# A change to a kernel

A Trainium2 kernel in raw Bass. Each change is traced through the code before it is run; then its result is given, and at the end why.

## The kernel

This version passes the check below. Parts that the changes do not touch are left out, as marked.

~~~python
import itertools
from contextlib import ExitStack
import concourse.bass as bass
from concourse import mybir
ALU = mybir.AluOpType
ACT = mybir.ActivationFunctionType
F32 = mybir.dt.float32
F16 = mybir.dt.float16
BF16 = mybir.dt.bfloat16
I32 = mybir.dt.int32
AX = mybir.AxisListType
P = 128
TOK = 256
SUB = TOK // P
TRIPLES = [(1, 2, 3), (1, 4, 5), (1, 7, 6), (2, 4, 6), (2, 5, 7), (3, 4, 7), (3, 6, 5)]
GAM = (1, -1, 1, 1)
TAU = (-1, 1, -1, -1)
G2 = (-1, 1)
# ... lines 19 to 37 left out
def plan():
    e = octonion_signs()
    part, q, pr, r = {}, {}, {}, {}
    for K in range(4):
# ... lines 42 to 65 left out
    for K in range(4):
        for h in range(2):
            total = {}
            def add(w, f, i):
                for j, s in w:
                    total[j, i] = total.get((j, i), 0) + s * f
# ... lines 72 to 85 left out
def down_plan():
    e = octonion_signs()
    corr = {}
    for h in range(2):
        for v in range(2):
            for K in range(4):
                for p in range(4):
# ... lines 93 to 95 left out
                    if given != e[K + 4 * h][p + 4 * v]:
                        assert (h, v, p) not in corr
                        corr[h, v, p] = (K, weight((j + 4 * (h ^ v), 8 * e[K + 4 * h][p + 4 * v])))
            assert sorted(corr[h, v, p][0] for p in range(4)) == [0, 1, 2, 3]
    return corr
def build(nc, x, cond, cond_w, w_gate, w_up, w_down, out, count):
    NB, C, D = x.shape
    NQ = w_gate.shape[1]
    NT = NB * C // TOK
    BPT = TOK // C
    assert D == 8 * P and 2 * C == P and w_gate.shape == w_up.shape == w_down.shape == (P, NQ, 8, P)
    CHUNKS = [(K, w) for w in range(NQ) for K in range(4)]
    NC = len(CHUNKS)
# ... lines 109 to 114 stand in the diff
    Y_AFTER = {1: 0, 2: 1, 4: 2, 5: 3}
    NORM_AFTER = 7
    Y_AT_FIRST = {(1, 1): 0, (2, 1): 1, (3, 0): 2, (3, 1): 3}
    NORM_AT_FIRST = (4, 1)
    TERN_AFTER = {1: (1, 1), 3: (0, 2), 5: (1, 2)}
# ... lines 120 to 128 left out
    wq, wpr, wr = plan()
    corr = down_plan()
    def both(j, a, b):
        return weight((j, a), (j + 4, b))
    order = [both(j, 1, 1) for j in range(4)] + [both(j, 1, -1) for j in range(4)]
    order += [both(j, -1, -1) for j in range(1, 4)] + [both(j, -1, 1) for j in range(1, 4)]
    order += [weight((1, 1), (4, 1)), weight((6, 1), (7, 1)), weight((1, -1), (4, 1)), weight((6, 1), (7, -1))]
    order += [weight((4, 1)), weight((7, 1)), weight((4, -1))]
    slots = {w: n for n, w in enumerate(order)}
    assert set(slots) == {w[0] for w in [*wr.values(), *wpr.values()]} | set(wq.values())
    NSLOT = len(slots)
    NBUILD = 8
    xr = x.rearrange("b c t -> (b c) t")
    outr = out.rearrange("b c t -> (b c) t")
    with ExitStack() as ctx:
        def sb(name, shape, dt):
# ... lines 145 to 151 stand in the diff
        y_f = sb("y_f", [P, NOP, TOK], F32)
        y_sq = sb("y_sq", [P, 8, TOK], BF16)
        h_op = sb("h_op", [P, NC, 2, 2, TOK], F16)
        z_op = sb("z_op", [P, NR, 2, 4, TOK], F16)
        h_f = sb("h_f", [P, NC, 2, TOK], F32)
        h_pairs = sb("h_pairs", [P, 2, 2, TOK], F32)
        z_f = sb("z_f", [P, 4, TOK], F32)
        x_in = sb("x_in", [P, SUB, D], F32)
        o_sb = sb("o_sb", [P, SUB, D], F32)
        cond_bd = sb("cond_bd", [P, SUB, P], F32)
# ... lines 162 to 170 stand in the diff
        idx_sb = sb("idx_sb", [1, NB], I32)
        small = sb("small", [P, 64], F32)
        ps = ctx.enter_context(nc.psum_tensor("ps", [P, 8, 512], F32))
        h_op_f32 = h_op[:].rearrange("p a b c t -> p (a b c t)").bitcast(F32)
        z_op_f16 = z_op[:].rearrange("p a b c t -> p (a b c t)")
        raw_n = 8 * P
        def of_window(ap, n):
            return ap[:, n * raw_n:(n + 1) * raw_n].rearrange("p (j o) -> p j o", j=8)
        raw = [[of_window(h_op_f32, 2 * w + m) for w in range(NQ)] for m in range(2)]
        tern = [[of_window(z_op_f16, 2 * w + m) for w in range(NQ)] for m in range(2)]
        raw_down_at = z_op_f16[:, 2 * NQ * raw_n:].bitcast(F32)
        raw_down = [of_window(raw_down_at, w) for w in range(NQ)]
# ... lines 183 to 189 left out
        scale = [col(7), col(8), col(9)]
# ... lines 191 to 209 left out
        def gate_scale(T):
            return of_tile(T, 7)
        def up_scale(T):
            return of_tile(T, 8)
        def down_scale(T):
            return of_tile(T, 9)
        Q_BANK, Y_BANK = 6, 7
        def bank_r(s, m):
            return ps[:, 3 * s + m, :].rearrange("p (h t) -> p h t", h=2)
        def bank_pr(s):
            return ps[:, 3 * s + 2, :].rearrange("p (m t) -> p m t", m=2)
        bank_q = ps[:, Q_BANK, :].rearrange("p (m t) -> p m t", m=2)
# ... lines 222 to 227 stand in the diff
        bank_mix = ps[:, Y_BANK, :].rearrange("p (r o) -> p r o", r=4)
        def down_banks(s):
            return {"c0": ps[:, 3 * s, :].rearrange("p (k o) -> p k o", k=4),
                    "c1": ps[:, 3 * s + 1, :].rearrange("p (k o) -> p k o", k=4),
                    "u0": ps[:, 3 * s + 2, :].rearrange("p (r h o) -> p r h o", r=2, h=2),
                    "u1": ps[:, Q_BANK + s, :].rearrange("p (r h o) -> p r h o", r=2, h=2)}
        gate_loaded = [sem(f"gate_loaded_{w}") for w in range(NQ)]
        up_loaded = [sem(f"up_loaded_{w}") for w in range(NQ)]
# ... lines 236 to 239 left out
        residual_loaded = [sem(f"residual_loaded_{s}") for s in range(SUB)]
        out_stored = [sem(f"out_stored_{s}") for s in range(SUB)]
        ones_set = sem("ones_set")
        ident_set = sem("ident_set")
# ... lines 244 to 252 left out
        slots_built = [sem("gate_slots_built"), sem("up_slots_built")]
# ... lines 254 to 261 left out
        scales_set = sem("scales_set")
        y_hi_ready = sem("y_hi_ready")
        y_ready = sem("y_ready")
        q_done = sem("q_done")
        q_copied = sem("q_copied")
        pr_done = sem("pr_done")
        gate_done = sem("gate_done")
        up_done = sem("up_done")
        p_ready = sem("p_ready")
        g_ready = sem("g_ready")
# ... lines 272 to 277 stand in the diff
        pairs_ready = sem("pairs_ready")
        z_ready = sem("z_ready")
        pairs_ready_dve = sem("pairs_ready_dve")
        z_ready_dve = sem("z_ready_dve")
        z_hi_ready = sem("z_hi_ready")
        z_lo_ready = sem("z_lo_ready")
        down_c_done = sem("down_c_done")
        down_u_done = sem("down_u_done")
        ud_ready = sem("ud_ready")
# ... lines 287 to 289 left out
        o_mixed = sem("o_mixed")
        o_ready = sem("o_ready")
        NS = 10
        z_dve = h_f[:, NC - 4:NC, 1, :]
        def last_rounds(T):
# ... lines 295 to 303 stand in the diff
                    (slice(a, a + 1), signs[a]) for a in range(2)]
# ... lines 305 to 312 stand in the diff
            for r in range(4):
                r1, r0 = divmod(r, 2)
                terms = []
                for a in range(2):
                    first = 4 * (h ^ v) + 2 * a
                    sign = f[2 * a] * (1, parity(r1))[a]
                    other = parity(r0) if f[2 * a] == f[2 * a + 1] else -parity(r0)
                    terms += [(first, sign), (first + 1, sign * other)]
                mixes[h, v, r] = sorted(terms, key=lambda t: -t[1])
        MIXES = [(w, h, v) for w in range(NQ) for h, v in F_SIGN]
        assert len(MIXES) == len(MIX_AT)
        wd_last = ps[:, 0:2, :].rearrange("p k (r h o) -> p k r h o", r=2, h=2)
        def last_back(dve, r0):
            o = o_sb[:, 1, :].rearrange("p (h a b o) -> p h a b o", h=2, a=2, b=2)
            terms = wd_last[:, :, r0]
# ... lines 328 to 330 left out
            sign = parity(r0)
# ... lines 332 to 335 left out
        def back_to_outputs(eng, s, r0):
            o = o_sb[:, s, :].rearrange("p (h a b o) -> p h a b o", h=2, a=2, b=2)
            for h in range(2):
                for k0 in range(2):
# ... lines 340 to 342 left out
                    for k1, sign in k1_runs:
                        dst = o[:, h, k1, k0, :]
# ... lines 345 to 361 left out
        def _(sp):
# ... lines 363 to 370 left out
            def rows(T, s):
                return slice(T * TOK + s * P, T * TOK + (s + 1) * P)
            def load_residual(T, s):
                if T > 0:
                    sp.wait_ge(out_stored[s], 16 * T)
                sp.dma_start(o_sb[:, s, :], xr[rows(T, s), :]).then_inc(residual_loaded[s], 16)
            def store(T, s):
                sp.wait_ge(o_ready, SUB * T + s + 1)
                sp.dma_start(outr[rows(T, s), :], o_sb[:, s, :]).then_inc(out_stored[s], 16)
# ... lines 380 to 385 left out
            for w in range(NQ):
                sp.dma_start(raw[1][w], w_up[:, w]).then_inc(up_loaded[w], 16)
# ... lines 388 to 391 left out
            sp.wait_ge(down_c_ready, len(corr))
# ... lines 393 to 402 left out
            store(NT - 1, 0)
            for h in range(2):
                cols = slice(h * D // 2, (h + 1) * D // 2)
                sp.wait_ge(c_added, SUB * NT + h)
                sp.dma_start(outr[rows(NT - 1, 1), cols], o_sb[:, 1, cols]).then_inc(out_stored[1], 16)
            for s in range(SUB):
                sp.wait_ge(out_stored[s], 16 * (NT + s))
        @block.gpsimd
        def _(pool):
            pool.memset(ones[:], 1.0).then_inc(ones_set, 1)
            pool.memset(cond_bd[:], 0.0).then_inc(cond_zeroed, 1)
# ... lines 414 to 421 stand in the diff
                return pool.tensor_tensor(dst, a, b, ALU.add if sign > 0 else ALU.subtract)
            def sum_y(T):
                pool.wait_ge(y_copied, 4 * T + 4)
                if T > 0:
                    pool.wait_ge(y_ready, NY * T)
                for lo, hi in ((0, 1), (1, 2), (2, 4)):
                    signed_add(y_f[:, 8 + lo:8 + hi], y_f[:, lo:hi], y_f[:, 4 + lo:4 + hi], TAU[lo]
                               ).then_inc(y_summed, 1)
                pool.wait_ge(y_summed, 5 * T + 3)
                for b in range(2):
                    signed_add(y_f[:, 12 + b], y_f[:, 8 + 2 * b], y_f[:, 9 + 2 * b], T2[b]
                               ).then_inc(y_summed, 1)
            assert TAU[2] == TAU[3]
            def round_of_z(T, k):
                n = (NR - 1) * T + k
                pool.wait_ge(h_copied, NC * T + 4 * (k // 2) + 4)
                if n > 0:
                    pool.wait_ge(z_ready, n)
                pair_up(signed_add, k, h_pairs).then_inc(pairs_ready, 1)
                pool.wait_ge(pairs_ready, n + 1)
                if k > 0:
# ... lines 443 to 450 stand in the diff
                if T > 0:
                    for s in range(SUB):
                        back(pool, T - 1, s)
                if T == 0:
                    pool.wait_ge(slots_built[1], NQ * NBUILD)
# ... lines 456 to 468 left out
        def _(act):
            def copy_y(T, r):
# ... lines 471 to 473 left out
                act.activation(y_f[:, 2 * r:2 * r + 2, :], bank_y(T, r), ACT.Copy).then_inc(y_copied, 1)
# ... lines 475 to 477 left out
            def y_hi(T):
                act.wait_ge(scales_set, NS * T + 5)
                if T > 0:
                    act.wait_ge(pr_done, NC * T)
                    act.wait_ge(up_done, NC * T)
                for i, ops in enumerate(Y_PIECES):
                    if i == NY - 1:
                        act.wait_ge(y_summed, 5 * T + 5)
                    act.activation(y_op[:, ops, 0, :], y_f[:, ops], ACT.Copy, scale=y_up(T)
# ... lines 487 to 504 stand in the diff
                else:
                    act.wait_ge(z_ready, (NR - 1) * T + k + 1)
                if T == 0 and k % 2 == 0:
                    for m in range(2):
# ... lines 509 to 515 stand in the diff
                if (c, half) in Y_AT_FIRST:
                    copy_y(1, Y_AT_FIRST[c, half])
            def chunk(T, c):
                n, u, s = NC * T + c, NU * T + c // 2, c % 2
                if s == 0:
# ... lines 521 to 533 stand in the diff
                n = SUB * T + s
                act.wait_ge(down_u_done, n + 1)
                act.wait_ge(scales_set, NS * (T + 1))
                if T > 0:
                    act.wait_ge(wd_ready, n - 1)
                act.activation(ud_sb[:, s], down_banks(s)["u1"], ACT.Copy, scale=down_scale(T)).then_inc(ud_ready, 1)
            def mix_out(i):
                w, h, v = MIXES[i]
                act.wait_ge(down_mixed, i + 1)
                act.activation(down_u[:, w, v, :, h, :], bank_mix, ACT.Copy).then_inc(down_u_ready, 1)
            def sum_abs(n, src, size, dst):
                if n > 0:
                    act.wait_ge(abs_summed, n)
                act.activation(junk[:, 0:size], src, ACT.Abs, accum_out=dst).then_inc(abs_summed, 1)
# ... lines 548 to 550 left out
            for w in range(NQ):
                act.dma_start(raw[0][w], w_gate[:, w]).then_inc(gate_loaded[w], 16)
# ... lines 553 to 556 left out
            act.wait_ge(ones_set, 1)
# ... lines 558 to 569 left out
            for T in range(NT):
                for c in range(NC):
                    chunk(T, c)
                    if T == 0 and c in CORR_AFTER:
                        act.wait_ge(tern_ready[2], NQ)
                        i = per_chunk * CORR_AFTER.index(c)
                        for (h, v, p), (_, ((j, eight),)) in corr_list[i:i + per_chunk]:
                            act.activation(down_c[:, :, v, p, h, :], tern_down[:, :, j, :], ACT.Copy,
                                           scale=float(eight)).then_inc(down_c_ready, 1)
# ... lines 579 to 591 left out
        def _(dve):
            def signed_add(dst, a, b, sign):
                return dve.tensor_tensor(dst, a, b, ALU.add if sign > 0 else ALU.subtract)
            def scales(m):
                dve.wait_ge(totals_ready, m + 1)
                src = totals(m)
                if m < 2:
                    dve.tensor_reduce(total[m], src, AX.X, ALU.add).then_inc(total_ready, 1)
                    dve.wait_ge(total_ready, m + 1)
                    src = total[m]
                for dst, f in ((scale[m], 1.0), (half[m], 0.5), (minus_half[m], -0.5)):
                    dve.tensor_scalar(dst, src, f / count, None, ALU.mult).then_inc(scale_ready, 1)
            def scales_of_ffn():
                dve.wait_ge(scale_ready, 6)
                dve.tensor_scalar(bound_scale, scale[0], scale[1], float(D), ALU.mult, ALU.mult).then_inc(
                    fixed_scales, 1)
                dve.tensor_scalar(up_top, scale[1], TOP_H, None, ALU.mult).then_inc(fixed_scales, 1)
            def scale_of_down():
                dve.wait_ge(scale_ready, 9)
                dve.tensor_scalar(down_top, scale[2], 0.25 / TOP_H, None, ALU.mult).then_inc(fixed_scales, 1)
            def ternary(m, w, dst, src, n):
                dve.wait_ge(scale_ready, 3 * (m + 1))
                dve.tensor_scalar(dst, src, minus_half[m], None, ALU.is_lt).then_inc(compared, 1)
                dve.wait_ge(compared, n + 1)
# ... lines 616 to 624 stand in the diff
                signed_add(to(14, 2), t[:, 4:7:2], t[:, 1:8:6], 1).then_inc(built, 1)
                signed_add(to(16, 2), t[:, 4:7:2], t[:, 1:8:6], -1).then_inc(built, 1)
                dve.tensor_scalar(to(18, 2), t[:, 4:8:3], 1.0, None, ALU.mult).then_inc(built, 1)
                dve.tensor_scalar(to(20, 1), t[:, 4:5], -1.0, None, ALU.mult).then_inc(built, 1)
                dve.wait_ge(built, NBUILD * w + 2)
                dve.tensor_scalar(to(8, 3), to(1, 3), -1.0, None, ALU.mult).then_inc(built, 1)
                dve.tensor_scalar(to(11, 3), to(5, 3), -1.0, None, ALU.mult).then_inc(built, 1)
# ... lines 632 to 635 left out
            def y_scales(T):
                n = NS * T
                dve.wait_ge(norm_done, T + 1)
                dve.tensor_reduce(y_norm2(T), bank_norm, AX.X, ALU.max).then_inc(scales_set, 1)
                dve.wait_ge(scales_set, n + 1)
                dve.tensor_scalar(y_pow(T).bitcast(I32), y_norm2(T).bitcast(I32), 1, 0x7F800000,
                                  ALU.logical_shift_right, ALU.bitwise_and).then_inc(scales_set, 1)
                dve.wait_ge(scales_set, n + 2)
                dve.tensor_scalar(y_down(T), y_pow(T), SQRT_SHIFT / TOP_Y, 2.0 ** -64, ALU.mult, ALU.max
                                  ).then_inc(scales_set, 1)
                dve.wait_ge(scales_set, n + 3)
                dve.reciprocal(y_up(T), y_down(T)).then_inc(scales_set, 1)
                dve.tensor_scalar(gate_scale(T), y_down(T), scale[0], None, ALU.mult).then_inc(scales_set, 1)
            def h_scales(T):
                n = NS * T
                dve.wait_ge(fixed_scales, 2)
                dve.tensor_scalar(h_bound(T), y_norm2(T), bound_scale, 2.0 ** -100, ALU.mult, ALU.max
                                  ).then_inc(scales_set, 1)
                dve.wait_ge(scales_set, n + 6)
                dve.tensor_scalar(h_pow(T).bitcast(I32), h_bound(T).bitcast(I32), 0x7F800000, None, ALU.bitwise_and
                                  ).then_inc(scales_set, 1)
                dve.wait_ge(scales_set, n + 7)
                dve.reciprocal(h_up(T), h_pow(T)).then_inc(scales_set, 1)
                dve.wait_ge(scales_set, n + 8)
                dve.tensor_scalar(up_scale(T), y_down(T), up_top, h_up(T), ALU.mult, ALU.mult
                                  ).then_inc(scales_set, 1)
            def scale_down(T):
                dve.wait_ge(fixed_scales, 3)
                dve.tensor_scalar(down_scale(T), h_pow(T), down_top, None, ALU.mult).then_inc(scales_set, 1)
            def y_lo(T, pieces=range(NY)):
                dve.wait_ge(scales_set, NS * T + 5)
                for i in pieces:
                    ops = Y_PIECES[i]
                    dve.wait_ge(y_hi_ready, NY * T + i + 1)
                    dve.scalar_tensor_tensor(out=y_op[:, ops, 1, :], in0=y_f[:, ops], scalar=y_up(T),
# ... lines 671 to 698 stand in the diff
                dve.wait_ge(pr_done, n + 1)
                if n > 0:
                    dve.wait_ge(u_ready, n)
                if T > 0 and c == 0:
                    dve.wait_ge(z_ready_dve, T)
                signed_add(p_sb, bank_pr(s), q_sb[:], G2[K // 2] if K % 2 else 1).then_inc(p_ready, 1)
                if c > 0:
                    h_lo(T, c - 1)
                dve.wait_ge(p_ready, n + 1)
                dve.wait_ge(gate_done, n + 1)
                add_p(bank_r(s, 0), bank_r(s, 0), 0, K).then_inc(g_ready, 1)
                dve.wait_ge(up_done, n + 1)
                if n > 0:
                    dve.wait_ge(h_ready, n)
                add_p(u_sb[:], bank_r(s, 1), 1, K).then_inc(u_ready, 1)
                if c == 0:
                    dve.wait_ge(scales_set, NS * T + 9)
                dve.wait_ge(silu_ready, n + 1)
                dve.wait_ge(u_ready, n + 1)
                dve.scalar_tensor_tensor(out=bank_r(s, 0), in0=u_sb[:], scalar=up_scale(T), in1=bank_r(s, 0),
                                         op0=ALU.mult, op1=ALU.mult).then_inc(h_ready, 1)
            def add_down(T, s, halves=(0, 1)):
                n = SUB * T + s
                dve.wait_ge(scales_set, NS * (T + 1))
                dve.wait_ge(residual_loaded[s], 16 * (T + 1))
                dve.wait_ge(down_c_done, n + 1 + (halves[0] if T == NT - 1 else 0))
# ... lines 725 to 729 left out
            def mix_down(T, s):
                n = SUB * T + s
                dve.wait_ge(down_u_done, n + 1)
                dve.wait_ge(ud_ready, n + 1)
                if T > 0:
                    dve.wait_ge(o_ready, n - 1)
                at_end = T == NT - 1 and s == 1
                if at_end:
                    dve.wait_ge(c_added, n)
                for k1 in range(2):
                    dst = wd_last[:, k1] if at_end else wd_sb[:, s, k1]
                    last = dve.scalar_tensor_tensor(out=dst, in0=down_banks(s)["u0"],
                                                    scalar=down_scale(T), in1=ud_sb[:, s], op0=ALU.mult,
                                                    op1=ALU.subtract if k1 else ALU.add)
# ... lines 744 to 750 stand in the diff
            y_scales(0)
            dve.wait_ge(up_loaded[NQ - 1], 16)
            dve.tensor_reduce(abs_sum[1][:, NQ - 1:NQ], raw[1][NQ - 1].rearrange("p j o -> p (j o)"), AX.X, ALU.add,
                              apply_absolute_value=True).then_inc(abs_summed_dve, 1)
            scales(1)
# ... lines 756 to 762 left out
            for T in range(NT):
                for c in range(NC):
# ... lines 765 to 769 left out
                    if T == 0:
# ... lines 771 to 774 left out
                        if c in DOWN_AFTER:
                            w = DOWN_AFTER[c]
                            ternary(2, w, tern_down[:, w], raw_down[w], next(n_tern))
                    if T == 0 and c == SCALES_AFTER_FIRST:
                        scales_of_tile(1)
                    z_after = Z_LO_AFTER if T > 0 else Z_LO_AFTER_FIRST
                    if c in z_after:
# ... lines 782 to 787 stand in the diff
                    z_lo(T, k, len(Z_LO_AFTER) + i)
                if T + 1 < NT:
                    y_lo(T + 1)
                if T + 1 < NT:
                    for s in range(SUB):
                        add_down(T, s)
                    for s in range(SUB):
                        mix_down(T, s)
            T = NT - 1
# ... lines 797 to 799 left out
            dve.wait_ge(residual_loaded[1], 16 * NT)
            dve.wait_ge(wd_ready, SUB * NT)
# ... lines 802 to 808 left out
        def _(pe):
            def sum_abs(m):
                pe.wait_ge(abs_summed, (NQ, 2 * NQ - 1, 2 * NQ)[m])
# ... lines 812 to 814 left out
            def mix(i):
                w, h, v = MIXES[i]
                pe.wait_ge(tern_ready[2], w + 1)
                if i == 0:
                    pe.wait_ge(ident_set, 2)
                    pe.wait_ge(scales_set, NS + 1)
                else:
                    pe.wait_ge(down_u_ready, i)
                for r in range(4):
                    for t, (j, sign) in enumerate(mixes[h, v, r]):
                        mm = pe.matmul(bank_mix[:, r, :], (ident if sign > 0 else minus_ident)[:], tern_down[:, w, j, :],
                                       start=(r == 0 and t == 0), stop=(t == 3), skip_group_check=True)
                mm.then_inc(down_mixed, 1)
            def y_round(T, r):
# ... lines 829 to 831 left out
                if T > 0:
                    pe.wait_ge(y_squared, 4 * T + r)
                    if r == 0:
                        pe.wait_ge(scales_set, NS * (T - 1) + 1)
                        if T > 1:
                            pe.wait_ge(ud_ready, SUB * (T - 1))
# ... lines 838 to 841 left out
                for i in range(2):
                    for s in range(SUB):
                        f = P * (2 * r + i)
                        mm = pe.matmul(bank_y(T, r)[:, i, P * s:P * s + P], x_in[:, s, f:f + P], cond_bd[:, s, :],
                                       start=True, stop=True)
                mm.then_inc(y_done, 1)
            def row_norms(T):
                pe.wait_ge(y_squared, 4 * T + 4)
                for i in range(8):
                    mm = pe.matmul(bank_norm, ones_bf[:], y_sq[:, i, :], start=(i == 0), stop=(i == 7))
                mm.then_inc(norm_done, 1)
            def group(dst, m, terms):
                for i, (slot, q, op) in enumerate(terms):
                    for e in range(2):
# ... lines 856 to 861 stand in the diff
                if u > 0:
                    pe.wait_ge(q_copied, u)
                if T > 0 and c == 0:
                    pe.wait_ge(ud_ready, SUB * (T - 1) + 1)
                for m in range(2):
                    mm = group(bank_q[:, m], m, [(slots[wq[K // 2, b]], q, 12 + b) for b in range(2)])
                mm.then_inc(q_done, 1)
            def shared(T, c):
                K, q = CHUNKS[c]
                n, s = NC * T + c, c % 2
                if n >= 2:
                    pe.wait_ge(p_ready, n - 1)
                if T > 0 and c < 2:
                    pe.wait_ge(wd_ready, SUB * (T - 1) + c + 1)
                for m in range(2):
                    mm = group(bank_pr(s)[:, m], m, [(slots[wpr[K, b][0]], q, 8 + wpr[K, b][1]) for b in range(2)])
                mm.then_inc(pr_done, 1)
            def own(T, c):
                K, q = CHUNKS[c]
                n, s = NC * T + c, c % 2
                if T > 0 and c < 2:
                    pe.wait_ge(c_added, SUB * (T - 1) + c + 1)
                for m in range(2):
                    if n >= 2:
                        if m == 0:
                            pe.wait_ge(h_lo_ready, n - 1)
                            pe.wait_ge(h_copied, n - 1)
                        else:
                            pe.wait_ge(u_ready, n - 1)
                    if T == 0 and c % 4 == 0:
                        pe.wait_ge(slots_built[m], NBUILD * (q + 1))
                    for h in range(2):
                        mm = group(bank_r(s, m)[:, h], m, [(slots[wr[h, K, p][0]], q, wr[h, K, p][1])
# ... lines 895 to 900 stand in the diff
                    pe.wait_ge(y_ready, NY * T + 3)
                    shared_pair(T, c)
                    shared(T, c)
                    return
                if T == 0 and c % 4 == 0:
                    for m in range(2):
                        pe.wait_ge(slots_built[m], NBUILD * (c // 4 + 1))
# ... lines 908 to 910 left out
                if T == 0:
                    first_tile_at(c, 0)
                own(T, c)
                if T == 0:
                    first_tile_at(c, 1)
            def first_tile_at(c, half):
                if (c, half) in MIX_AT:
                    mix(MIX_AT.index((c, half)))
                if (c, half) in Y_AT_FIRST:
                    y_round(1, Y_AT_FIRST[c, half])
                if (c, half) == NORM_AT_FIRST:
                    row_norms(1)
            def down_c_of(w, halves=(0, 1)):
                for p in range(4):
# ... lines 925 to 936 stand in the diff
                begun = set() if first else set(names)
                ends = {bank: i for i, (bank, *_) in enumerate(products)}
                for i, (bank, place, operand, weights) in enumerate(products):
                    mm = pe.matmul(banks[bank][:, place], operand[:, P * s:P * s + P], weights,
                                   start=(bank not in begun), stop=(last and i == ends[bank]), skip_group_check=True)
                    begun.add(bank)
# ... lines 943 to 958 stand in the diff
                for w in range(2):
                    down_part(1, down_u_of(w), w == 0, False, ("u0", "u1"))
                down_part(0, down_c_of(2), False, True).then_inc(down_c_done, 1)
                pe.wait_ge(z_lo_ready, n + NR)
                down_part(0, down_u_of(2), False, True).then_inc(down_u_done, 1)
                down_part(1, down_u_of(2), False, True).then_inc(down_u_done, 1)
                for h in range(2):
                    for w in range(NQ):
                        mm = down_part(1, down_c_of(w, (h,)), w == 0, w == NQ - 1, (f"c{h}",))
                    mm.then_inc(down_c_done, 1)
            def down(T):
                n = SUB * T
                done = NC * (T + 1)
                if T == 0:
                    pe.wait_ge(down_c_ready, len(corr))
                    pe.wait_ge(down_u_ready, len(MIXES))
                for s in range(SUB):
                    down_banks_free(T, s)
                    if s == 0:
                        pe.wait_ge(q_copied, NU * (T + 1))
                    else:
# ... lines 980 to 985 stand in the diff
                for s in range(SUB):
                    down_part(s, down_c_of(2), False, True).then_inc(down_c_done, 1)
                pe.wait_ge(z_lo_ready, NR * (T + 1))
                for s in range(SUB):
                    down_part(s, down_u_of(2), False, True).then_inc(down_u_done, 1)
            pe.wait_ge(ones_set, 4)
# ... lines 992 to 998 left out
            for T in range(NT):
                for c in range(NC):
                    if T == 0 and c == 1:
                        pe.wait_ge(scale_ready, 6)
                        pe.wait_ge(scales_set, 1)
# ... lines 1004 to 1015 left out
def kernel(**inputs):
# ... lines 1017 to 1026 left out
    count = inputs["L0_ffn_w_gate"].size
# ... lines 1028 to 1041 left out
~~~

## The check

Each version is built for the chip and then run in the instruction-level simulator with its race detector on. The run must end, and the outputs must be finite and agree with the reference within bounds. A version can fail by a data race, a semaphore race, a deadlock, NaN or inf, wrong values, a read of memory that it has not written, or a refusal by the build. The simulator fills memory that was never written with NaN and refuses most reads of bytes that still belong to an earlier tile.

## Change 1, to the kernel above

~~~diff
--- before.py
+++ after.py
@@ -109,6 +109,9 @@
     NU = NC // 2
     NR = 2 * NQ
     NOP = 14
+    THIRD, LAST = NQ - 1, count // 8 // P - (NQ - 1) * P
+    ROWS = (P, P, LAST)
+    C3 = 4 * THIRD
     TOP_Y = float(2 ** 14)
     TOP_H = float(2 ** 14)
     SQRT_SHIFT = float(2 ** 64)
@@ -145,7 +148,8 @@
             return ctx.enter_context(nc.sbuf_tensor(name, shape, dt))
         def sem(name):
             return ctx.enter_context(nc.semaphore(name))
-        table = [sb("gate_table", [P, NSLOT, NQ, P], F16), sb("up_table", [P, NSLOT, NQ, P], F16)]
+        table = [sb("gate_table", [P, NSLOT, THIRD, P], F16), sb("up_table", [P, NSLOT, THIRD, P], F16)]
+        third_table = sb("third_table", [P, NSLOT, 2, LAST], F16)
         down_u = sb("down_u", [P, NQ, 2, 4, 2, P], F16)
         down_c = sb("down_c", [P, NQ, 2, 4, 2, P], F16)
         y_op = sb("y_op", [P, NOP, 2, TOK], F16)
@@ -162,9 +166,11 @@
         q_sb = sb("q_sb", [P, 2, TOK], F32)
         pu_sb = sb("pu_sb", [P, 2, 2, TOK], F32)
         p_sb, u_sb = pu_sb[:, 0], pu_sb[:, 1]
+        odd_gu_sb = sb("odd_gu_sb", [P, 2 * SUB, 2, LAST], F32)
         ud_sb = sb("ud_sb", [P, SUB, 2, 2, P], F32)
         wd_sb = sb("wd_sb", [P, SUB, 2, 2, 2, P], F32)
         ident = sb("ident", [P, P], F16)
+        ident_f32 = sb("ident_f32", [P, P], F32)
         ones = sb("ones", [P, P], F32)
         minus_ident = sb("minus_ident", [P, P], F16)
         ones_bf = sb("ones_bf", [P, P], BF16)
@@ -222,6 +228,23 @@
         def bank_y(T, r):
             n = [Y_BANK, 0, 1, 2][r] if T == 0 else Y_BANK
             return ps[:, n, :].rearrange("p (i t) -> p i t", i=2)
+        W3 = 2 * LAST
+        def bank_own3(c, s):
+            return ps[:, 3 * (c % 2) + 1 + s, 0:2 * W3].rearrange("p (h r) -> p h r", h=2)
+        def bank_pr3(c, s):
+            return ps[:, 3 * (c % 2) + 1 + s, 2 * W3:3 * W3]
+        bank_q3 = ps[:, Q_BANK, 0:SUB * W3].rearrange("p (s r) -> p s r", s=SUB)
+        q3_sb = q_sb[:].rearrange("p m t -> p (m t)")[:, 0:SUB * W3].rearrange("p (s r) -> p s r", s=SUB)
+        pu_flat = pu_sb[:].rearrange("p a m t -> p (a m t)")
+        p3_sb = pu_flat[:, 0:SUB * W3].rearrange("p (s r) -> p s r", s=SUB)
+        even_gu = pu_flat[:, SUB * W3:3 * SUB * W3].rearrange("p (a m r) -> p a m r", a=2 * SUB, m=2)
+        def gu3(c):
+            return odd_gu_sb[:] if c % 2 else even_gu
+        def turned_bank(T, c):
+            n = 3 * (c % 2) if T == 0 or c != NC - 2 else Y_BANK
+            return ps[0:LAST, n, :].rearrange("p (h t) -> p h t", h=2)
+        def h_bank(T, c):
+            return turned_bank(T, c) if c >= C3 else bank_r(c % 2, 0)
         bank_norm = ps[:, Y_BANK, 0:TOK]
         def totals(m):
             return ps[:, Y_BANK, TOK:TOK + 1] if m == 2 else ps[:, 3 + m, 0:NQ]
@@ -272,6 +295,8 @@
         u_ready = sem("u_ready")
         silu_ready = sem("silu_ready")
         h_ready = sem("h_ready")
+        h_turned = sem("h_turned")
+        p3_ready = sem("p3_ready")
         h_hi_ready = sem("h_hi_ready")
         h_copied = sem("h_copied")
         h_lo_ready = sem("h_lo_ready")
@@ -295,9 +320,10 @@
             ks = range(len(Z_LO_AFTER), NR)
             return ks if T + 1 < NT else ks[::-1]
         def z_of(k):
-            return z_dve if k == NR - 1 else z_f[:]
+            return (z_dve if k == NR - 1 else z_f)[0:ROWS[k // 2]]
         def pair_up(add, k, pairs):
             w, v = divmod(k, 2)
+            n_rows = ROWS[w]
             for r0 in range(2):
                 signs = [KAPPA[2 * a + 1 + 4 * v] * parity(r0) for a in range(2)]
                 a_runs = [(slice(0, 2), signs[0])] if signs[0] == signs[1] else [
@@ -305,8 +331,8 @@
                 for a, sign in a_runs:
                     c = 4 * w + 2 * a.start
                     n = a.stop - a.start
-                    op = add(pairs[:, a, r0, :], h_f[:, c:c + 2 * n - 1:2, v, :],
-                             h_f[:, c + 1:c + 2 * n:2, v, :], sign)
+                    op = add(pairs[0:n_rows, a, r0, :], h_f[0:n_rows, c:c + 2 * n - 1:2, v, :],
+                             h_f[0:n_rows, c + 1:c + 2 * n:2, v, :], sign)
             return op
         mixes = {}
         for (h, v), f in F_SIGN.items():
@@ -414,8 +440,9 @@
             pool.memset(ones_bf[:], 1.0).then_inc(ones_set, 1)
             pool.memset(ident[:], 0.0).then_inc(ones_set, 1)
             pool.memset(minus_ident[:], 0.0).then_inc(ones_set, 1)
-            pool.wait_ge(ones_set, 4)
-            for dst, value in ((ident, 1.0), (minus_ident, -1.0)):
+            pool.memset(ident_f32[:], 0.0).then_inc(ones_set, 1)
+            pool.wait_ge(ones_set, 5)
+            for dst, value in ((ident, 1.0), (minus_ident, -1.0), (ident_f32, 1.0)):
                 pool.affine_select(out=dst[:], in_=dst[:], compare_op=ALU.not_equal, fill=value, base=0,
                                    pattern=[[-1, P]], channel_multiplier=1).then_inc(ident_set, 1)
             def signed_add(dst, a, b, sign):
@@ -443,8 +470,9 @@
                     pool.wait_ge(z_lo_ready, NR * T + k)
                 elif T > 0:
                     pool.wait_ge(z_lo_ready, NR * T)
-                signed_add(z_f[:, 0:2], h_pairs[:, 0], h_pairs[:, 1], 1)
-                signed_add(z_f[:, 2:4], h_pairs[:, 0], h_pairs[:, 1], -1).then_inc(z_ready, 1)
+                z, pairs = z_of(k), h_pairs[0:ROWS[k // 2]]
+                signed_add(z[:, 0:2], pairs[:, 0], pairs[:, 1], 1)
+                signed_add(z[:, 2:4], pairs[:, 0], pairs[:, 1], -1).then_inc(z_ready, 1)
             pool.wait_ge(slots_built[0], NBUILD)
             sum_y(0)
             for T in range(NT):
@@ -487,18 +515,22 @@
                                    ).then_inc(y_hi_ready, 1)
             def split_h(T, c):
                 n, s = NC * T + c, c % 2
-                act.wait_ge(h_ready, n + 1)
+                if c >= C3:
+                    act.wait_ge(h_turned, 4 * T + c - C3 + 1)
+                else:
+                    act.wait_ge(h_ready, n + 1)
                 if T > 0 and c == 0:
                     act.wait_ge(down_u_done, SUB * T)
                 if T == 0 and c % 4 == 0:
                     act.wait_ge(tern_ready[0], c // 4 + 1)
                     act.wait_ge(tern_ready[1], c // 4 + 1)
-                act.activation(h_op[:, c, :, 0, :], bank_r(s, 0), ACT.Copy).then_inc(h_hi_ready, 1)
+                rows = slice(0, ROWS[c // 4])
+                act.activation(h_op[rows, c, :, 0, :], h_bank(T, c), ACT.Copy).then_inc(h_hi_ready, 1)
                 if T > 0 and c % 4 == 0:
                     act.wait_ge(pairs_ready, (NR - 1) * (T - 1) + min(2 * (c // 4) + 2, NR - 1))
                     if c == NC - 4:
                         act.wait_ge(z_lo_ready, NR * T)
-                act.activation(h_f[:, c], bank_r(s, 0), ACT.Copy).then_inc(h_copied, 1)
+                act.activation(h_f[rows, c], h_bank(T, c), ACT.Copy).then_inc(h_copied, 1)
             def z_hi(T, k):
                 if k == NR - 1:
                     act.wait_ge(z_ready_dve, T + 1)
@@ -509,7 +541,7 @@
                         act.wait_ge(slots_built[m], NBUILD * min(NQ, k + 2))
                     if k > 0:
                         act.wait_ge(tern_ready[2], NQ)
-                act.activation(z_op[:, k, 0], z_of(k), ACT.Copy).then_inc(z_hi_ready, 1)
+                act.activation(z_op[0:ROWS[k // 2], k, 0], z_of(k), ACT.Copy).then_inc(z_hi_ready, 1)
             def first_tile_at(c, half):
                 if (c, half) in MIX_AT:
                     mix_out(MIX_AT.index((c, half)))
@@ -521,13 +553,23 @@
                     act.wait_ge(q_done, u + 1)
                     if n > 0:
                         act.wait_ge(p_ready, n)
-                    act.activation(q_sb[:], bank_q, ACT.Copy).then_inc(q_copied, 1)
-                if c > 0:
+                    if c >= C3:
+                        act.activation(q3_sb, bank_q3, ACT.Copy).then_inc(q_copied, 1)
+                    else:
+                        act.activation(q_sb[:], bank_q, ACT.Copy).then_inc(q_copied, 1)
+                if 0 < c <= C3:
                     split_h(T, c - 1)
                 if T == 0:
                     first_tile_at(c, 0)
                 act.wait_ge(g_ready, n + 1)
-                act.activation(bank_r(s, 0), bank_r(s, 0), ACT.Silu, scale=gate_scale(T)).then_inc(silu_ready, 1)
+                if c >= C3:
+                    act.wait_ge(u_ready, n + 1)
+                    gate = gu3(c)[:, :, 0]
+                    act.activation(gate, gate, ACT.Silu, scale=gate_scale(T)).then_inc(silu_ready, 1)
+                    if c > C3:
+                        split_h(T, c - 1)
+                else:
+                    act.activation(bank_r(s, 0), bank_r(s, 0), ACT.Silu, scale=gate_scale(T)).then_inc(silu_ready, 1)
                 if T == 0:
                     first_tile_at(c, 1)
             def copy_down(T, s):
@@ -616,9 +658,9 @@
                 dve.scalar_tensor_tensor(out=dst, in0=src, scalar=half[m], in1=dst, op0=ALU.is_gt,
                                          op1=ALU.subtract).then_inc(tern_ready[m], 1)
             def build_table(m, w):
-                t, built = tern[m][w], slots_built[m]
+                t, built = tern[m][w][:, :, 0:ROWS[w]], slots_built[m]
                 def to(a, n):
-                    return table[m][:, a:a + n, w, :]
+                    return third_table[:, a:a + n, m, :] if w == THIRD else table[m][:, a:a + n, w, :]
                 dve.wait_ge(tern_ready[m], w + 1)
                 signed_add(to(0, 4), t[:, 0:4], t[:, 4:8], 1).then_inc(built, 1)
                 signed_add(to(4, 4), t[:, 0:4], t[:, 4:8], -1).then_inc(built, 1)
@@ -671,28 +713,68 @@
                                              in1=y_op[:, ops, 0, :], op0=ALU.mult, op1=ALU.subtract
                                              ).then_inc(y_ready, 1)
             def h_lo(T, c):
-                n, s = NC * T + c, c % 2
+                n, rows = NC * T + c, slice(0, ROWS[c // 4])
                 dve.wait_ge(h_hi_ready, n + 1)
                 dve.wait_ge(h_copied, n + 1)
-                dve.tensor_tensor(h_op[:, c, :, 1, :], bank_r(s, 0), h_op[:, c, :, 0, :], ALU.subtract
+                dve.tensor_tensor(h_op[rows, c, :, 1, :], h_bank(T, c), h_op[rows, c, :, 0, :], ALU.subtract
                                   ).then_inc(h_lo_ready, 1)
             def z_lo(T, k, i=None):
                 dve.wait_ge(z_hi_ready, NR * T + (k if i is None else i) + 1)
-                dve.tensor_tensor(z_op[:, k, 1], z_of(k), z_op[:, k, 0], ALU.subtract).then_inc(z_lo_ready, 1)
+                rows = slice(0, ROWS[k // 2])
+                dve.tensor_tensor(z_op[rows, k, 1], z_of(k), z_op[rows, k, 0], ALU.subtract).then_inc(z_lo_ready, 1)
             def last_round_of_z(T):
                 dve.wait_ge(h_copied, NC * (T + 1))
                 dve.wait_ge(h_ready, NC * (T + 1))
                 pair_up(signed_add, NR - 1, pu_sb).then_inc(pairs_ready_dve, 1)
                 dve.wait_ge(pairs_ready_dve, T + 1)
-                signed_add(z_dve[:, 0:2], pu_sb[:, 0], pu_sb[:, 1], 1)
-                signed_add(z_dve[:, 2:4], pu_sb[:, 0], pu_sb[:, 1], -1).then_inc(z_ready_dve, 1)
+                z, pairs = z_of(NR - 1), pu_sb[0:LAST]
+                signed_add(z[:, 0:2], pairs[:, 0], pairs[:, 1], 1)
+                signed_add(z[:, 2:4], pairs[:, 0], pairs[:, 1], -1).then_inc(z_ready_dve, 1)
             def add_p(dst, bank, m, K):
                 pm = p_sb[:, m:m + 1, :]
                 if GAM[K] > 0:
                     return dve.tensor_tensor(dst, bank, pm.broadcast_to([P, 2, TOK]), ALU.add)
                 signed_add(dst[:, 0], bank[:, 0], p_sb[:, m], 1)
                 return signed_add(dst[:, 1], bank[:, 1], p_sb[:, m], -1)
+            def add_p3(c, s, K):
+                dst, own, p = gu3(c), bank_own3(c, s), p3_sb[:, s]
+                both = dst[:, 2 * s:2 * s + 2].rearrange("p h m r -> p h (m r)")
+                if GAM[K] > 0:
+                    return dve.tensor_tensor(both, own, p3_sb[:, s:s + 1].broadcast_to([P, 2, W3]), ALU.add)
+                signed_add(both[:, 0], own[:, 0], p, 1)
+                return signed_add(both[:, 1], own[:, 1], p, -1)
+            def third_chunk(T, c):
+                n, u, K = NC * T + c, NU * T + c // 2, CHUNKS[c][0]
+                if c == C3:
+                    h_lo(T, c - 1)
+                if c > C3 + 1:
+                    h_lo(T, c - 2)
+                dve.wait_ge(q_copied, u + 1)
+                dve.wait_ge(u_ready, n)
+                if c == C3:
+                    dve.wait_ge(h_ready, n)
+                if c > C3 + 1:
+                    dve.wait_ge(h_turned, 4 * T + c - C3 - 1)
+                elif T > 0 and c == C3 + 1:
+                    dve.wait_ge(h_turned, 4 * T)
+                sign = G2[K // 2] if K % 2 else 1
+                dve.wait_ge(gate_done, n + 1)
+                signed_add(p3_sb[:, 0], bank_pr3(c, 0), q3_sb[:, 0], sign).then_inc(p3_ready, 1)
+                dve.wait_ge(p3_ready, 4 * T + c - C3 + 1)
+                add_p3(c, 0, K).then_inc(g_ready, 1)
+                dve.wait_ge(up_done, n + 1)
+                signed_add(p3_sb[:, 1], bank_pr3(c, 1), q3_sb[:, 1], sign).then_inc(p_ready, 1)
+                dve.wait_ge(p_ready, n + 1)
+                add_p3(c, 1, K).then_inc(u_ready, 1)
+                dve.wait_ge(u_ready, n + 1)
+                dve.wait_ge(silu_ready, n + 1)
+                gate, up = gu3(c)[:, :, 0], gu3(c)[:, :, 1]
+                dve.scalar_tensor_tensor(out=gate, in0=up, scalar=up_scale(T), in1=gate, op0=ALU.mult, op1=ALU.mult
+                                         ).then_inc(h_ready, 1)
             def chunk(T, c):
+                if c >= C3:
+                    third_chunk(T, c)
+                    return
                 n, u = NC * T + c, NU * T + c // 2
                 K, s = CHUNKS[c][0], c % 2
                 dve.wait_ge(q_copied, u + 1)
@@ -744,7 +826,7 @@
                 last.then_inc(wd_ready, 1)
             n_tern = itertools.count()
             def ternary_of(m, w):
-                ternary(m, w, tern[m][w], raw[m][w], next(n_tern))
+                ternary(m, w, tern[m][w][:, :, 0:ROWS[w]], raw[m][w][:, :, 0:ROWS[w]], next(n_tern))
             scales(0)
             ternary_of(0, 0)
             build_table(0, 0)
@@ -782,6 +864,7 @@
                         z_lo(T, z_after[c])
                     if T > 0 and T + 1 < NT and c == NORM_AFTER + 1:
                         scales_of_tile(T + 1)
+                h_lo(T, NC - 2)
                 h_lo(T, NC - 1)
                 last_round_of_z(T)
                 for i, k in enumerate(last_rounds(T)):
@@ -856,6 +939,62 @@
                         mm = pe.matmul(dst, table[m][:, slot, q, :], y_op[:, op, e, :],
                                        start=(i == 0 and e == 0), stop=(i == len(terms) - 1 and e == 1))
                 return mm
+            def group3(dst, s, terms):
+                for i, (slot, op) in enumerate(terms):
+                    for e in range(2):
+                        mm = pe.matmul(dst, y_op[:, op, e, P * s:P * s + P],
+                                       third_table[:, slot].rearrange("p m r -> p (m r)"),
+                                       start=(i == 0 and e == 0), stop=(i == len(terms) - 1 and e == 1))
+                return mm
+            def third_chunk(T, c):
+                n, u, K = NC * T + c, NU * T + c // 2, CHUNKS[c][0]
+                if T == 0 and c == C3:
+                    for m in range(2):
+                        pe.wait_ge(slots_built[m], NBUILD * NQ)
+                if c % 2 == 0:
+                    pe.wait_ge(q_copied, u)
+                    for s in range(SUB):
+                        mm = group3(bank_q3[:, s], s, [(slots[wq[K // 2, b]], 12 + b) for b in range(2)])
+                    mm.then_inc(q_done, 1)
+                pe.wait_ge(u_ready, n - 1)
+                pe.wait_ge(p_ready, n - 1)
+                for s in range(SUB):
+                    mm = group3(bank_pr3(c, s), s, [(slots[wpr[K, b][0]], 8 + wpr[K, b][1]) for b in range(2)])
+                    if s:
+                        mm.then_inc(pr_done, 1)
+                    for h in range(2):
+                        mm = group3(bank_own3(c, s)[:, h], s, [(slots[wr[h, K, p][0]], wr[h, K, p][1])
+                                                               for p in range(4)])
+                    mm.then_inc(up_done if s else gate_done, 1)
+                    if T == 0 and s == 0:
+                        first_tile_at(c, 0)
+                if T == 0:
+                    first_tile_at(c, 1)
+                if c > C3:
+                    turn(T, c - 1)
+            def turn(T, c):
+                n = NC * T + c
+                if c < NC - 2:
+                    pe.wait_ge(h_lo_ready, n - 1)
+                    pe.wait_ge(h_copied, n - 1)
+                elif c == NC - 2:
+                    if T == 0:
+                        pe.wait_ge(ident_set, 3)
+                        pe.wait_ge(h_lo_ready, n - 1)
+                        pe.wait_ge(h_copied, n - 1)
+                    elif T + 1 < NT:
+                        pe.wait_ge(scales_set, NS * (T + 1) + 1)
+                    else:
+                        pe.wait_ge(ud_ready, SUB * T)
+                else:
+                    pe.wait_ge(h_lo_ready, n - 1)
+                    pe.wait_ge(h_copied, n - 1)
+                pe.wait_ge(h_ready, n + 1)
+                for h in range(2):
+                    for s in range(SUB):
+                        mm = pe.matmul(turned_bank(T, c)[:, h, P * s:P * s + P], gu3(c)[:, 2 * s + h, 0], ident_f32[:],
+                                       start=True, stop=True)
+                mm.then_inc(h_turned, 1)
             def shared_pair(T, c):
                 K, q = CHUNKS[c]
                 u = NU * T + c // 2
@@ -895,6 +1034,9 @@
                                                            for p in range(4)])
                     mm.then_inc(up_done if m else gate_done, 1)
             def gate_up(T, c):
+                if c >= C3:
+                    third_chunk(T, c)
+                    return
                 if c == 0:
                     pe.wait_ge(y_ready, NY * T + 2)
                     own(T, c)
@@ -925,12 +1067,13 @@
                     for v in range(2):
                         for e in range(2):
                             for h in halves:
-                                yield (f"c{h}", corr[h, v, p][0], h_op[:, 4 * w + p, v, e], down_c[:, w, v, p, h])
+                                yield (f"c{h}", corr[h, v, p][0], h_op[0:ROWS[w], 4 * w + p, v, e],
+                                       down_c[0:ROWS[w], w, v, p, h])
             def down_u_of(w):
                 for v in range(2):
                     for e in range(2):
                         for r in range(4):
-                            yield f"u{r // 2}", r % 2, z_op[:, 2 * w + v, e, r], down_u[:, w, v, r]
+                            yield f"u{r // 2}", r % 2, z_op[0:ROWS[w], 2 * w + v, e, r], down_u[0:ROWS[w], w, v, r]
             def down_part(s, products, first, last, names=("c0", "c1", "u0", "u1")):
                 banks = down_banks(s)
                 products = list(products)
@@ -943,16 +1086,18 @@
                 return mm
             def down_banks_free(T, s):
                 done = NC * (T + 1)
-                pe.wait_ge(h_lo_ready, done - 1 + s)
-                pe.wait_ge(h_copied, done - 1 + s)
+                turned = done if s else done - 1 if T == 0 else done - 3
+                pe.wait_ge(h_lo_ready, turned)
+                pe.wait_ge(h_copied, turned)
                 pe.wait_ge(u_ready, done - 1 + s)
-                pe.wait_ge(p_ready, done - 1 + s)
             def last_down(T):
                 n = NR * T
                 down_banks_free(T, 0)
                 pe.wait_ge(q_copied, NU * (T + 1))
                 for w in range(2):
                     down_part(0, down_c_of(w), w == 0, False)
+                    if w == 0:
+                        turn(T, NC - 1)
                     pe.wait_ge(z_lo_ready, n + 2 * w + 2)
                     down_part(0, down_u_of(w), w == 0, False)
                 down_banks_free(T, 1)
@@ -980,6 +1125,8 @@
                         pe.wait_ge(scales_set, NS * (T + 1) + 1)
                     for w in range(2):
                         down_part(s, down_c_of(w), w == 0, False)
+                        if s == 0 and w == 0:
+                            turn(T, NC - 1)
                         pe.wait_ge(z_lo_ready, NR * T + 2 * w + 2)
                         down_part(s, down_u_of(w), w == 0, False)
                 pe.wait_ge(h_lo_ready, done)
~~~

### Trace

1. The hunks in order.
   - Constants: THIRD=2, ROWS=(128,128,LAST), C3=8.
   - SBUF: the tables lose window 2; `third_table`, `odd_gu_sb` and `ident_f32` are added.
   - PSUM views: own3/pr3 on banks 1, 2, 4, 5; q3 on bank 6; turned banks 0, 3 and sometimes 7. SBUF views: p3 and even_gu inside `pu_sb`.
   - Semaphores `h_turned` and `p3_ready`. Row slices in `pair_up`, `z_of`, `z_hi`, `z_lo`, `h_lo`, `split_h`.
   - Pool: a fifth memset and a third `affine_select`.
   - ACT: q3 copy, silu in SBUF, later `split_h`.
   - DVE: `third_chunk`, `add_p3`, sliced ternaries and tables, `h_lo(NC-2)` after the loop.
   - PE: `group3`, `third_chunk`, `turn`, sliced down products, new waits in `down_banks_free`, which drops p_ready.

2. Space and shapes. NQ=3, so NC=12, NU=6, NR=6. `order` gives NSLOT=4+4+3+3+4+3=21. Tables go from 32256 to 21504 bytes and third_table adds 84·LAST; odd_gu adds 32·LAST and ident_f32 512. SBUF does not grow while LAST is at most 88. A PSUM bank holds 512 fp32 and pr3 ends at 6·LAST; even_gu ends at 12·LAST of 1024. Both fit for LAST up to 85. The value of `count` comes from an input that is not printed; an FFN of about 8/3 × 1024 columns gives 341 rows per octonion component and LAST=85, exactly this limit.

3. Matmul legality. `group3` has 128 token columns as stationary and 2·LAST contiguous columns as moving, giving [128, 2·LAST]. `turn` takes gu3 [128, LAST] and the fp32 identity, giving [LAST, 128]. Do starts in a shared bank erase sums? The Trainium skill's PSUM page says first_mm clears bits, not data. pr3, own h=0 and own h=1 each finish before the next starts, so nothing still accumulates when bits are cleared.

4. DVE operands. p3 = pr3 (PSUM) ± q3 (SBUF); `add_p3` is own3 (PSUM) with p3 (SBUF). Each has only one PSUM input. Does token-on-partition break the per-partition scales? `bank_norm` comes from an all-ones matmul and is max-reduced, so every partition holds the same value; the scales remain right.

5. PSUM reuse by PE, tile 0. c=8 writes banks 1, 2, last read by chunk 6: `u_ready` and `p_ready` at n-1=7 cover it. c=9 writes 4, 5, and value 8 covers chunk 7. c=10 writes 1, 2, read by chunk 8's p3/own3 operations; value 9 covers its u, which follows its g on in-order DVE. Bank 6 waits q_copied u (4, then 5). DVE reads bank 1 only after gate_done, which follows own3(0), and bank 2 only after up_done, so PE is not in those banks.

6. SBUF reuse. c=8 overwrites p_sb/u_sb after `u_ready` 8 and `h_ready` 8. c=10 overwrites even_gu after `h_turned` 4T+1, turn(8). c=11 overwrites odd_gu after 4T+2, turn(9). For T>0, c=9 waits 4T, last tile's turn(11). q3_sb at c=10 is rewritten after p_ready 10, which DVE issued after waiting chunk 9's p3_ready. `last_round_of_z` overwrites even_gu after h_copied 12(T+1), which includes chunk 10's turn. These reuses are ordered.

7. Turned banks. turn(8) writes bank 0 after h_lo_ready 7 and h_copied 7 (chunk 6). turn(9) writes bank 3 after 8 (chunk 7). turn(10) in tile 0 writes bank 0 after 9 (chunk 8). turn(11) uses bank 3 after 10 (chunk 9). For middle T, turn(10) uses bank 7 after scales_set 10(T+1)+1, the read of the next tile's norm; the y rounds precede that. In the last tile it waits ud_ready 2T, the last read of down(T-1)'s u1. DVE reaches that norm scale at c=8, before PE's turn at the end of c=11.

8. Is `ident_f32` ready for turn(8)? In tile 0 only c=10 waits `ident_set` 3; turn(8) and turn(9) come earlier, and `mix` waits only 2. Pool issues the third affine_select before `sum_y(0)`. The chain runs y_summed 5 → `y_hi` last piece → y_hi_ready → DVE y_lo → y_ready → PE's y operands, including ops 12 and 13, formed by those last sums and consumed by chunk 0. The memory model must take later Pool completion as covering earlier Pool work; the kernel already needs that for the z halves, where only the second signals z_ready. By that chain the select precedes every PE product on op 12, hence turn(8). The fifth memset is covered by `pool.wait_ge(ones_set, 5)`, and PE's wait for 4 concerns the first four, signalled in order.

9. Progress through c=8..11. ACT at 8 copies q3, does split_h(7), then silu after u_ready. DVE at 8 does h_lo(7) first; ACT supplies it before waiting g_ready. ACT at 9 runs silu(9), then split_h(8), which needs turn(8) at PE's chunk 9 end. DVE at 10 takes h_lo(8) and at 11 h_lo(9). PE's mix at (c,0) needs the mix_out of an earlier position, after silu(c-1); PE already finished chunk c-1, so it arrives. At (c,1) ACT waits turn(c-1) before mix_out, while PE issues mix and then turn without waiting for that mix_out. No cycle.

10. Tile end. T=0: `down_banks_free` with s=0 waits 11 h_lo values; turn(10) ended PE's chunk 11 and DVE does `h_lo(T, NC - 2)` after its loop. T>0 asks 12(T+1)-3, since bank 0 then last held chunk 8. turn(11) follows down_c_of(0) and precedes the z_lo wait, so split_h(11) and h_lo(11) can run. s=1 asks all 12, which frees banks 3 and 7. The removed p_ready wait: banks 2 and 5 are last read by s=1's p3 and u; DVE waits p_ready before u, so u_ready 11 or 12 covers both.

11. Unwritten rows. h_op, h_f, z_f and z_op of window 2 are written on rows 0 to LAST; `pair_up`, z operations and down operands slice the same rows. z_dve uses v=1 of chunks 8..11, read into pu_sb before it is overwritten. tern columns above LAST are no longer written; `build_table` slices them off, and down ternaries stay full. third_table's 21 slots come from the same eight builds, both m, and PE waits 24 of each.

12. Weighing. No printed line leaves an access unordered or a wait unmet. The riskiest access is turn(8)'s read of `ident_f32` with no direct wait; `act.wait_ge(y_summed, 5 * T + 5)` closes it through Pool order. The residue is the unprinted `count` and the unprinted ACT tail. The forecast is a pass.

Verdict before the run: it passes the check (chance of passing: 79 in 100).

### Result

The version passed the check.

## Why change 1 passed

A near version failed with a data race:

~~~text
PsumBankConflict: PSUM bank conflict (core 0): DVE READ(ps) and the earlier PE WRITE(ps) both use PSUM bank 1, partitions 0-31, and nothing orders them: the earlier instruction is PE instruction #515 and engine DVE is only synchronized with PE instructions through #483.
Prior Instruction I-5210 :  PE Matmult out=[dt.float32@ps_set+682:[[4096, 128], [1, 170]]] in=[dt.float16@third_table_set+2210:[[3570, 128], [1, 170]], dt.float16@y_op_set+3840:[[7168, 128], [1, 128]]] start_tensor_calc=False stop_tensor_calc=True tile_size=(128, 128) tile_position=(0, 0)  update:S[gate_done]++1
[cut]
~~~

From that version to this one (the hunks that bear on the fault; one other is left out):

~~~diff
--- before.py
+++ after.py
@@ -232,6 +232,6 @@
         def bank_own3(c, s):
             return ps[:, 3 * (c % 2) + 1 + s, 0:2 * W3].rearrange("p (h r) -> p h r", h=2)
-        def bank_pr3(c):
-            return ps[:, 3 * (c % 2) + 1:3 * (c % 2) + 3, 2 * W3:3 * W3]
+        def bank_pr3(c, s):
+            return ps[:, 3 * (c % 2) + 1 + s, 2 * W3:3 * W3]
         bank_q3 = ps[:, Q_BANK, 0:SUB * W3].rearrange("p (s r) -> p s r", s=SUB)
         q3_sb = q_sb[:].rearrange("p m t -> p (m t)")[:, 0:SUB * W3].rearrange("p (s r) -> p s r", s=SUB)
@@ -745,22 +746,24 @@
             def third_chunk(T, c):
                 n, u, K = NC * T + c, NU * T + c // 2, CHUNKS[c][0]
-                dve.wait_ge(q_copied, u + 1)
-                dve.wait_ge(pr_done, n + 1)
-                dve.wait_ge(u_ready, n)
-                if c == C3:
-                    dve.wait_ge(h_ready, n)
-                signed_add(p3_sb, bank_pr3(c), q3_sb, G2[K // 2] if K % 2 else 1).then_inc(p_ready, 1)
                 if c == C3:
                     h_lo(T, c - 1)
                 if c > C3 + 1:
                     h_lo(T, c - 2)
-                dve.wait_ge(p_ready, n + 1)
+                dve.wait_ge(q_copied, u + 1)
+                dve.wait_ge(u_ready, n)
+                if c == C3:
+                    dve.wait_ge(h_ready, n)
                 if c > C3 + 1:
                     dve.wait_ge(h_turned, 4 * T + c - C3 - 1)
                 elif T > 0 and c == C3 + 1:
                     dve.wait_ge(h_turned, 4 * T)
+                sign = G2[K // 2] if K % 2 else 1
                 dve.wait_ge(gate_done, n + 1)
+                signed_add(p3_sb[:, 0], bank_pr3(c, 0), q3_sb[:, 0], sign).then_inc(p3_ready, 1)
+                dve.wait_ge(p3_ready, 4 * T + c - C3 + 1)
                 add_p3(c, 0, K).then_inc(g_ready, 1)
                 dve.wait_ge(up_done, n + 1)
+                signed_add(p3_sb[:, 1], bank_pr3(c, 1), q3_sb[:, 1], sign).then_inc(p_ready, 1)
+                dve.wait_ge(p_ready, n + 1)
                 add_p3(c, 1, K).then_inc(u_ready, 1)
                 dve.wait_ge(u_ready, n + 1)
@@ -957,13 +960,13 @@
                 pe.wait_ge(p_ready, n - 1)
                 for s in range(SUB):
-                    mm = group3(bank_pr3(c)[:, s], s, [(slots[wpr[K, b][0]], 8 + wpr[K, b][1]) for b in range(2)])
-                mm.then_inc(pr_done, 1)
-                if T == 0:
-                    first_tile_at(c, 0)
-                for s in range(SUB):
+                    mm = group3(bank_pr3(c, s), s, [(slots[wpr[K, b][0]], 8 + wpr[K, b][1]) for b in range(2)])
+                    if s:
+                        mm.then_inc(pr_done, 1)
                     for h in range(2):
                         mm = group3(bank_own3(c, s)[:, h], s, [(slots[wr[h, K, p][0]], wr[h, K, p][1])
                                                                for p in range(4)])
                     mm.then_inc(up_done if s else gate_done, 1)
+                    if T == 0 and s == 0:
+                        first_tile_at(c, 0)
                 if T == 0:
                     first_tile_at(c, 1)
~~~

The place most easily broken is the third window's sharing of banks. `bank_pr3(c, s)` and `bank_own3(c, s)` lie in one bank, `3 * (c % 2) + 1 + s`. While PE writes the own product there, DVE must not read the shared product beside it, although the columns differ.

`dve.wait_ge(gate_done, n + 1)` stands before the first p3 operation, and `dve.wait_ge(up_done, n + 1)` before the second. Each signal sits on the last own matmul of its bank. Reuse two chunks later is held by PE's waits for `u_ready` and `p_ready` at n - 1.

The near version read both banks after `pr_done` alone, while PE went on to `bank_own3(c, 0)`. Its message shows that write: element 682 is 512 + 170, the h=1 half in bank 1, and the matmul carries `gate_done`. DVE was synchronized only through #483, against #515. The reader is likely the single p3 `signed_add`; the message does not name it. Windows 0 and 1 may still wait on `pr_done`, because `bank_pr` has bank 3s + 2 to itself.

The rule is in the message and on the Trainium skill's PSUM page: two engines in one bank and quadrant need ordering, even at disjoint columns. A chip run is not run.

The trace in hindsight. The forecast was right. Step 5 decided it: "DVE reads bank 1 only after gate_done, which follows own3(0)", and bank 2 only after `up_done`. That is exactly the order missing from the near version.

Only the count in steps 1 and 8 is loose, since the "fifth memset" is Pool's sixth (`cond_bd` has one too) and the fifth counted by `ones_set`.

Step 2 took LAST=85 from a guess at `count`, which is unprinted. The message's width of 170 = 2·LAST confirms it, so `pr3` ends at column 510 of 512 and `even_gu` at 1020 of 1024. The pass also settles step 8's doubt for the simulator: the indirect Pool chain was accepted for `ident_f32`. Step 12 named that access as the riskiest; the near run points to the shared bank.

To carry over. When a layout change puts two matmul results into one PSUM bank and quadrant, and PE does not wait for the reader of the first before it writes the second, check that this reader waits for the signal on the last matmul into that bank, not merely for its own operand's signal.
